# A change to a kernel

A Trainium2 kernel in raw Bass. Each change is traced through the code before it is run; then its result is given, and at the end why.

## The inputs

From the reference program:

~~~python
kernel_name = 'mk_dlrm_tower_d1_rec_r8_f91a1b'
~~~

The reference program's inputs, by name, type and shape:

~~~text
dense_ctx: float32 [2048, 16]
ids: int32 [2048, 39]
tbl_0: float32 [1000, 16]
tbl_1: float32 [1000, 16]
tbl_2: float32 [125000, 16]
tbl_3: float32 [12500, 16]
tbl_4: float32 [12500, 16]
tbl_5: float32 [1000, 16]
tbl_6: float32 [125000, 16]
tbl_7: float32 [12500, 16]
tbl_8: float32 [125000, 16]
tbl_9: float32 [12500, 16]
tbl_10: float32 [1000, 16]
tbl_11: float32 [1250, 16]
tbl_12: float32 [125000, 16]
tbl_13: float32 [125000, 16]
tbl_14: float32 [1000, 16]
tbl_15: float32 [12500, 16]
tbl_16: float32 [125000, 16]
tbl_17: float32 [1000, 16]
tbl_18: float32 [1250, 16]
tbl_19: float32 [1250, 16]
tbl_20: float32 [125000, 16]
tbl_21: float32 [125000, 16]
tbl_22: float32 [12500, 16]
tbl_23: float32 [12500, 16]
tbl_24: float32 [1000, 16]
tbl_25: float32 [1000, 16]
tbl_26: float32 [125000, 16]
tbl_27: float32 [1250, 16]
tbl_28: float32 [125000, 16]
tbl_29: float32 [125000, 16]
tbl_30: float32 [12500, 16]
tbl_31: float32 [12500, 16]
tbl_32: float32 [1000, 16]
tbl_33: float32 [125000, 16]
tbl_34: float32 [1000, 16]
tbl_35: float32 [125000, 16]
tbl_36: float32 [12500, 16]
tbl_37: float32 [1000, 16]
tbl_38: float32 [12500, 16]
W_top1: float32 [272, 512]
b_top1: float32 [512]
W_top2: float32 [512, 256]
b_top2: float32 [256]
W_top3: float32 [256, 1]
L0_rec_W0: float32 [128, 1521]
L0_rec_W1: float32 [128, 4992]
~~~

## The kernel

This version passes the check below.

~~~python
import numpy as np
import concourse.bass as bass
from concourse import mybir
from contextlib import ExitStack
F = 39
D = 16
B = 2048
H = 128
SHIFTS = (F + 1) // 2
PER_TILE = 3
KT = -(-SHIFTS // PER_TILE)
ROWS = PER_TILE * F
TB = 128
TILES = B // TB
CB = 32
COLS = CB * D
CPT = TB // CB
TPI = 2
CPI = CPT * TPI
NB = TB * TPI
ITERS = B // NB
Q = COLS // 128
QB = CB // Q
FO = F + 1
ET = 4
DPB = D // ET
H1, H2 = 512, 256
M1, M2 = H1 // 128, H2 // 128
ET_STEPS = ((2, 4), (2, 5), (2, 6), (3, 0))
MLP1_STEPS = ((6, 0), (6, 1), (6, 2), (6, 4), (6, 5), (6, 6))
MLP2_STEPS = ((7, 1), (7, 2), (7, 3), (7, 4))
MLP3_STEP = (7, 6)
LO_RING = 2
RING = 4
REPS = KT + 1
REP_BANKS = 3
LAYER1 = ((0, 2, 1, 1, 1, 1, 1),) + 3 * ((2, 1, 1, 1, 1, 1, 1),) + ((2, 2, 1, 1, 1, 1, 0),)
def after(engine, semaphore, value):
    if isinstance(value, int) and value <= 0:
        return
    engine.wait_ge(semaphore, value)
def rows_of(k):
    return min(PER_TILE, SHIFTS - k * PER_TILE) * F
def fields_at(c, k):
    if not 1 <= c <= len(LAYER1):
        return range(0)
    first = sum(map(sum, LAYER1[:c - 1])) + sum(LAYER1[c - 1][:k])
    return range(first, first + LAYER1[c - 1][k])
def rep_bank(c, item):
    n = c * REPS + item
    return n % REP_BANKS if n + 1 < CPI * REPS else (n - 2) % REP_BANKS
def rep_before(c, item):
    bank, back = rep_bank(c, item), 0
    while True:
        item -= 1
        if item < 0:
            item, c, back = KT, (c - 1) % CPI, back + 1
        if rep_bank(c, item) == bank:
            return back, item
def chunk_after(it, c):
    return (it, c + 1) if c + 1 < CPI else (it + 1, 0)
def chunk_before(it, c):
    return (it, c - 1) if c else (it - 1, CPI - 1)
def cin_tower(nc, dense_t, ids, tables, w_top1, b_top1, w_top2, b_top2, w_top3, w0, w1,
              select, identity, out):
    f32, f32r, i32 = mybir.dt.float32, mybir.dt.float32r, mybir.dt.int32
    ALU = mybir.AluOpType
    ACT = mybir.ActivationFunctionType
    ctx = ExitStack()
    with ctx:
        def sb(name, shape, dt=f32):
            return ctx.enter_context(nc.sbuf_tensor(name, shape, dt))
        def ps(name, shape, dt=f32):
            return ctx.enter_context(nc.psum_tensor(name, shape, dt))
        def sem(name):
            return ctx.enter_context(nc.semaphore(name))
        SELECTED = ROWS + SHIFTS * F + 2 * FO
        select_r = sb("select_r", [2 * F, SELECTED], f32r)
        ident = sb("ident", [128, 128])
        w0_hi = sb("w0_hi", [ROWS, KT, H], f32r)
        w0_lo = sb("w0_lo", [ROWS, KT, H], f32r)
        w1T = sb("w1T", [H, F, H])
        wt1_cin = sb("wt1_cin", [128, 2, H1])
        wt1_dense = sb("wt1_dense", [D, H1])
        wt2 = sb("wt2", [128, M1, H2])
        wt3 = sb("wt3", [128, M2])
        bias1 = sb("bias1", [128, M1])
        bias2 = sb("bias2", [128, M2])
        ids_sb = [sb(f"ids_sb{n}", [128, F], i32) for n in range(2)]
        e_rows = [sb(f"e_rows{n}", [128, F * D]) for n in range(2)]
        e_parts = sb("e_parts", [128, D, 2, F])
        eT = [sb(f"eT{n}", [2 * F, TB, D], f32r) for n in range(2)]
        e3 = [sb(f"e3_{n}", [ROWS, COLS]) for n in range(2)]
        products = sb("products", [ROWS, RING, COLS])
        product_hi = sb("product_hi", [ROWS, RING, COLS], f32r)
        product_lo = sb("product_lo", [ROWS, LO_RING, COLS], f32r)
        x1 = sb("x1", [H, COLS])
        x1T_hi = sb("x1T_hi", [128, Q, H], f32r)
        x1T_lo = sb("x1T_lo", [128, Q, H], f32r)
        e_cols = sb("e_cols", [128, Q, 2, FO], f32r)
        e_diag = [sb(f"e_diag{n}", [128, QB, Q, 2, FO], f32r) for n in range(2)]
        G = sb("G", [H, FO, 2 * NB])
        staging = G[:, :, :].rearrange("p f b -> p (f b)")
        w0_both = staging[0:ROWS, 0:2 * KT * H].rearrange("p (a k h) -> p a k h", a=2, k=KT)
        w0_sum = w0_both[:, 0, :, :]
        select_f = staging[0:2 * F, 2 * KT * H:2 * KT * H + SELECTED]
        z2 = sb("z2", [H, NB])
        dense_now = sb("dense_now", [D, NB])
        h1 = sb("h1", [128, M1, NB])
        h2 = sb("h2", [128, M2, NB])
        y = sb("y", [1, NB])
        rep_ps = [ps(f"rep_ps{n}", [128, COLS]) for n in range(REP_BANKS)]
        x1_ps = ps("x1_ps", [H, COLS])
        aux_ps = ps("aux_ps", [128, 512])
        g_ps = [ps(f"g_ps{n}", [128, QB * FO]) for n in range(2)]
        mlp_ps = ps("mlp_ps", [128, 2, NB])
        consts_loaded = sem("consts_loaded")
        w0_loaded = sem("w0_loaded")
        w1_loaded = sem("w1_loaded")
        dense_loaded = sem("dense_loaded")
        mlp_loaded = sem("mlp_loaded")
        select_ready = sem("select_ready")
        w0_step = sem("w0_step")
        w0_split = sem("w0_split")
        ids_loaded = [sem(f"ids_loaded{n}") for n in range(2)]
        gathered = [sem(f"gathered{n}") for n in range(2)]
        tiles_begun = sem("tiles_begun")
        e_hi_ready = sem("e_hi_ready")
        split_done = sem("split_done")
        eT_in_ps = sem("eT_in_ps")
        eT_ready = sem("eT_ready")
        e3_in_ps = sem("e3_in_ps")
        e3_ready = sem("e3_ready")
        rep_in_ps = sem("rep_in_ps")
        product_ready = sem("product_ready")
        hi_ready = sem("hi_ready")
        lo_ready = sem("lo_ready")
        contracted = sem("contracted")
        x1_ready = sem("x1_ready")
        e_in_ps = sem("e_in_ps")
        e_cols_ready = sem("e_cols_ready")
        e_diag_ready = sem("e_diag_ready")
        x1T_in_ps = sem("x1T_in_ps")
        x1T_hi_ready = sem("x1T_hi_ready")
        x1T_lo_ready = sem("x1T_lo_ready")
        g_in_ps = sem("g_in_ps")
        e_diag_free = sem("e_diag_free")
        g_ready = sem("g_ready")
        z2_in_ps = sem("z2_in_ps")
        z2_ready = sem("z2_ready")
        h1_in_ps = sem("h1_in_ps")
        h1_ready = sem("h1_ready")
        h2_in_ps = sem("h2_in_ps")
        h2_ready = sem("h2_ready")
        y_in_ps = sem("y_in_ps")
        y_ready = sem("y_ready")
        y_stored = sem("y_stored")
        block = ctx.enter_context(nc.Block())
        @block.sync
        def _(sp):
            for slot in range(TPI):
                sp.dma_start(ids_sb[slot][:, :], ids[slot * TB:(slot + 1) * TB, :]).then_inc(ids_loaded[slot], 16)
            sp.dma_start(ident[:, :], identity).then_inc(consts_loaded, 16)
            sp.dma_start(select_f, select).then_inc(consts_loaded, 16)
            sp.dma_start(w0_both, w0).then_inc(w0_loaded, 16)
            sp.dma_start(w1T[:, :, :], w1).then_inc(w1_loaded, 16)
            sp.dma_start(wt1_cin[:, :, :], w_top1[0:2 * H, :].rearrange("(k p) n -> p k n", p=128)).then_inc(mlp_loaded, 16)
            sp.dma_start(wt1_dense[:, :], w_top1[2 * H:2 * H + D, :]).then_inc(mlp_loaded, 16)
            sp.dma_start(wt2[:, :, :], w_top2.rearrange("(k p) n -> p k n", p=128)).then_inc(mlp_loaded, 16)
            sp.dma_start(wt3[:, :], w_top3).then_inc(mlp_loaded, 16)
            sp.dma_start(bias1[:, :], b_top1).then_inc(mlp_loaded, 16)
            sp.dma_start(bias2[:, :], b_top2).then_inc(mlp_loaded, 16)
            def spread(it, c):
                g = it * CPI + c
                sp.wait_ge(e_cols_ready, g + 1)
                sp.wait_ge(e_diag_free, g + 1)
                for b in range(QB):
                    sp.dma_start(e_diag[c % 2][b * D:(b + 1) * D, b, :, :, :].rearrange("p q a f -> p (q a f)").bitcast(f32),
                                 e_cols[b * D:(b + 1) * D, :, :, :].rearrange("p q a f -> p (q a f)").bitcast(f32)).then_inc(e_diag_ready, 16)
            def load_dense(it):
                after(sp, h1_in_ps, 2 * it)
                sp.dma_start(dense_now[:, :], dense_t[:, bass.ds(it * NB, NB)]).then_inc(dense_loaded, 16)
            def store_y(it):
                sp.wait_ge(y_ready, it + 1)
                sp.dma_start(out.rearrange("b o -> o b")[:, bass.ds(it * NB, NB)], y[:, :]).then_inc(y_stored, 16)
            def body(it, first=False, final=False):
                for c in range(CPI):
                    spread(it, c)
                    if c == 2 and not first:
                        load_dense(it - 1)
                    if c % CPT == 0 and not final:
                        slot = c // CPT
                        sp.wait_ge(gathered[slot], (it + 1) * (16 * F))
                        sp.dma_start(ids_sb[slot][:, :], ids[bass.ds((it + 1) * NB + slot * TB, TB), :]).then_inc(ids_loaded[slot], 16)
                if not first:
                    store_y(it - 1)
            body(0, first=True)
            with sp.Fori(1, ITERS - 1) as it:
                body(it)
            body(ITERS - 1, final=True)
            load_dense(ITERS - 1)
            store_y(ITERS - 1)
            sp.wait_ge(y_stored, 16 * ITERS)
        @block.gpsimd
        def _(pool):
            def body(it):
                for slot in range(TPI):
                    pool.wait_ge(ids_loaded[slot], it * 16 + 16)
                    after(pool, split_done, (it - 1) * TPI + slot + 1)
                    pool.sem_inc(tiles_begun, 1)
                    for f in range(F):
                        nc.gpsimd.indirect_dma_start(
                            out=e_rows[slot][:, f * D:(f + 1) * D], out_offset=None, in_=tables[f],
                            in_offset=bass.IndirectOffsetOnAxis(ap=ids_sb[slot][:, f:f + 1], axis=0),
                        ).then_inc(gathered[slot], 16)
            body(0)
            with pool.Fori(1, ITERS) as it:
                body(it)
        @block.tensor
        def _(pe):
            def columns(c):
                return eT[c // CPT][:, :, :].rearrange("r b d -> r (b d)")[:, c % CPT * COLS:(c % CPT + 1) * COLS]
            def transpose_e(t, n):
                pe.wait_ge(split_done, t + 1)
                after(pe, eT_ready, t * ET + n)
                for m in range(DPB):
                    last = nc.tensor.transpose(aux_ps[0:2 * F, m * TB:(m + 1) * TB],
                                               e_parts[:, n * DPB + m, :, :].rearrange("b q f -> b (q f)"), ident[:, :])
                last.then_inc(eT_in_ps, 1)
            def replicate(it, c, item):
                g = it * CPI + c
                if item == 0 and c % CPT == 0:
                    pe.wait_ge(eT_ready, (it * TPI + c // CPT + 1) * ET)
                back, before = rep_before(c, item)
                if before == 0:
                    after(pe, e3_ready, g - back + 1)
                else:
                    after(pe, product_ready, (g - back) * KT + before)
                bank = rep_ps[rep_bank(c, item)]
                if item == 0:
                    nc.tensor.matmul(bank[0:ROWS, :], select_r[:, 0:ROWS], columns(c), start=True, stop=True).then_inc(e3_in_ps, 1)
                else:
                    rows, at = rows_of(item - 1), item * ROWS
                    nc.tensor.matmul(bank[0:rows, :], select_r[:, at:at + rows], columns(c), start=True, stop=True).then_inc(rep_in_ps, 1)
            def contract(it, c, k):
                g = it * CPI + c
                if k == 0:
                    after(pe, x1_ready, g)
                pe.wait_ge(hi_ready, g * KT + k + 1)
                rows, slot = rows_of(k), (c * KT + k) % RING
                nc.tensor.matmul(x1_ps[:, :], w0_hi[0:rows, k, :], product_hi[0:rows, slot, :], start=(k == 0), stop=False)
                nc.tensor.matmul(x1_ps[:, :], w0_lo[0:rows, k, :], product_hi[0:rows, slot, :], start=False, stop=False)
                pe.wait_ge(lo_ready, g * KT + k + 1)
                last = nc.tensor.matmul(x1_ps[:, :], w0_hi[0:rows, k, :], product_lo[0:rows, (c * KT + k) % LO_RING, :],
                                        start=False, stop=(k == KT - 1))
                last.then_inc(contracted, 1)
            def spread_e(it, c):
                after(pe, x1T_lo_ready, it * CPI + c)
                for q in range(Q):
                    last = nc.tensor.matmul(aux_ps[:, q * 2 * FO:(q + 1) * 2 * FO], columns(c)[:, q * 128:(q + 1) * 128],
                                            select_r[:, ROWS + SHIFTS * F:SELECTED], start=True, stop=True)
                last.then_inc(e_in_ps, 1)
            def transpose_x1(it, c, final=False):
                g = it * CPI + c
                pe.wait_ge(x1_ready, g + 1)
                pe.wait_ge(e_cols_ready, g + 1)
                if (c % CPT, 0) == (2, 0) and not final:
                    pe.wait_ge(eT_ready, (it * TPI + c // CPT + 2) * ET)
                for q in range(Q):
                    last = nc.tensor.transpose(aux_ps[:, q * 128:(q + 1) * 128], x1[:, q * 128:(q + 1) * 128], ident[:, :])
                last.then_inc(x1T_in_ps, 1)
            def make_g(it, c, q):
                g = it * CPI + c
                if q == 0:
                    pe.wait_ge(x1T_hi_ready, g + 1)
                    pe.wait_ge(x1T_lo_ready, g + 1)
                    pe.wait_ge(e_diag_ready, (g + 1) * (16 * QB))
                after(pe, g_ready, Q * g + q - 1)
                for n, (x, part) in enumerate(((x1T_hi, 0), (x1T_hi, 1), (x1T_lo, 0))):
                    last = nc.tensor.matmul(g_ps[q % 2][:, :], x[:, q, :], e_diag[c % 2][:, :, q, part, :],
                                            start=(n == 0), stop=(n == 2))
                last.then_inc(e_diag_free if q == Q - 1 else g_in_ps, 1)
            def layer1(it, fields):
                for j in fields:
                    if j == 0:
                        pe.wait_ge(g_ready, Q * CPI * (it + 1))
                        after(pe, y_ready, it)
                    last = nc.tensor.matmul(mlp_ps[:, 0, :], w1T[:, j, :], G[:, j, bass.ds(it % 2 * NB, NB)],
                                            start=(j == 0), stop=(j == F - 1))
                    if j == F - 1:
                        last.then_inc(z2_in_ps, 1)
            def mlp1(it, third):
                if third == 0:
                    pe.wait_ge(z2_ready, it + 1)
                    pe.wait_ge(dense_loaded, 16 * (it + 1))
                if third == 3:
                    pe.wait_ge(h1_ready, it * M1 + 2)
                operands = ((wt1_cin[:, 0, :], G[:, F, bass.ds(it % 2 * NB, NB)]), (wt1_dense[:, :], dense_now[:, :]),
                            (wt1_cin[:, 1, :], z2[:, :]))
                for n in (2 * third, 2 * third + 1):
                    m, part = n // 3, n % 3
                    weights, x = operands[part]
                    last = nc.tensor.matmul(mlp_ps[:, m % 2, :], weights[:, m * 128:(m + 1) * 128], x,
                                            start=(part == 0), stop=(part == 2))
                if third % 3 == 2:
                    last.then_inc(h1_in_ps, 1)
            def mlp2(it, quarter):
                if quarter == 0:
                    pe.wait_ge(h1_ready, (it + 1) * M1)
                for n in (2 * quarter, 2 * quarter + 1):
                    m, k = n // M1, n % M1
                    last = nc.tensor.matmul(mlp_ps[:, m, :], wt2[:, k, m * 128:(m + 1) * 128], h1[:, k, :],
                                            start=(k == 0), stop=(k == M1 - 1))
                if quarter == 3:
                    last.then_inc(h2_in_ps, 1)
            def mlp3(it):
                pe.wait_ge(h2_ready, (it + 1) * M2)
                for k in range(M2):
                    last = nc.tensor.matmul(mlp_ps[0:1, 0, :], wt3[:, k:k + 1], h2[:, k, :], start=(k == 0), stop=(k == M2 - 1))
                last.then_inc(y_in_ps, 1)
            def chunk(it, c, first=False, final=False):
                has_last = not (first and c == 0)
                has_next = not (final and c == CPI - 1)
                next_tile = it * TPI + c // CPT + 1
                makes_eT = not (final and c >= CPT)
                last = chunk_before(it, c)
                for k in range(KT):
                    for item in ((k + 5, k + 6) if k == KT - 1 else (k + 5,)):
                        if item < REPS:
                            replicate(it, c, item)
                        elif has_next:
                            replicate(*chunk_after(it, c), item - REPS)
                    if makes_eT and (c % CPT, k) in ET_STEPS:
                        if (c % CPT, k) == ET_STEPS[0]:
                            pe.wait_ge(e_cols_ready, it * CPI + c + 1)
                        transpose_e(next_tile, ET_STEPS.index((c % CPT, k)))
                    if has_last:
                        if k == 1:
                            transpose_x1(*last, final and c >= CPT)
                        if k >= KT - Q:
                            make_g(*last, k - (KT - Q))
                    if k == 3:
                        spread_e(it, c)
                    if not first:
                        layer1(it - 1, fields_at(c, k))
                        if (c, k) in MLP1_STEPS:
                            mlp1(it - 1, MLP1_STEPS.index((c, k)))
                        if (c, k) in MLP2_STEPS:
                            mlp2(it - 1, MLP2_STEPS.index((c, k)))
                        if (c, k) == MLP3_STEP:
                            mlp3(it - 1)
                    contract(it, c, k)
            pe.wait_ge(consts_loaded, 32)
            for n in range(ET):
                transpose_e(0, n)
            pe.wait_ge(select_ready, 1)
            pe.wait_ge(w0_split, 2)
            for item in range(5):
                replicate(0, 0, item)
            for c in range(CPI):
                chunk(0, c, first=True)
            pe.wait_ge(w1_loaded, 16)
            pe.wait_ge(mlp_loaded, 6 * 16)
            with pe.Fori(1, ITERS - 1) as it:
                for c in range(CPI):
                    chunk(it, c)
            end = ITERS - 1
            for c in range(CPI):
                chunk(end, c, final=True)
            transpose_x1(end, CPI - 1)
            for q in range(Q):
                make_g(end, CPI - 1, q)
            layer1(end, range(F))
            for n in range(len(MLP1_STEPS)):
                mlp1(end, n)
            for n in range(len(MLP2_STEPS)):
                mlp2(end, n)
            mlp3(end)
        @block.scalar
        def _(act):
            def copy_eT(slot, t, n):
                act.wait_ge(eT_in_ps, t * ET + n + 1)
                nc.scalar.copy(eT[slot][:, :, n * DPB:(n + 1) * DPB].rearrange("r b d -> r d b"),
                               aux_ps[0:2 * F, :].rearrange("r (d b) -> r d b", b=TB)).then_inc(eT_ready, 1)
            def copy_e3(it, c):
                act.wait_ge(e3_in_ps, it * CPI + c + 1)
                nc.scalar.copy(e3[c % 2][:, :], rep_ps[rep_bank(c, 0)][0:ROWS, :]).then_inc(e3_ready, 1)
            def round_product(it, c, k):
                g = it * CPI + c
                act.wait_ge(product_ready, g * KT + k + 1)
                after(act, contracted, g * KT + k + 1 - RING)
                n, rows = c * KT + k, rows_of(k)
                nc.scalar.copy(product_hi[0:rows, n % RING, :], products[0:rows, n % RING, :]).then_inc(hi_ready, 1)
            def copy_x1(it, c):
                act.wait_ge(contracted, (it * CPI + c + 1) * KT)
                nc.scalar.copy(x1[:, :], x1_ps[:, :]).then_inc(x1_ready, 1)
            def round_x1T(it, c):
                act.wait_ge(x1T_in_ps, it * CPI + c + 1)
                nc.scalar.copy(x1T_hi[:, :, :].rearrange("p q i -> p (q i)"), aux_ps[:, :]).then_inc(x1T_hi_ready, 1)
            def copy_g(it, c, q):
                if q == Q - 1:
                    act.wait_ge(e_diag_free, it * CPI + c + 3)
                else:
                    act.wait_ge(g_in_ps, (it * CPI + c) * (Q - 1) + q + 1)
                nc.scalar.copy(G[:, :, bass.ds(it % 2 * NB + c * CB + q * QB, QB)].rearrange("i f b -> i b f"),
                               g_ps[q % 2][:, :].rearrange("i (b f) -> i b f", f=FO)).then_inc(g_ready, 1)
            def copy_z2(it):
                act.wait_ge(z2_in_ps, it + 1)
                nc.scalar.copy(z2[:, :], mlp_ps[:, 0, :]).then_inc(z2_ready, 1)
            def relu1(it, pair):
                act.wait_ge(h1_in_ps, it * 2 + pair + 1)
                for m in (2 * pair, 2 * pair + 1):
                    nc.scalar.activation(h1[:, m, :], mlp_ps[:, m % 2, :], ACT.Relu, bias=bias1[:, m:m + 1]).then_inc(h1_ready, 1)
            def relu2(it):
                act.wait_ge(h2_in_ps, it + 1)
                for m in range(M2):
                    nc.scalar.activation(h2[:, m, :], mlp_ps[:, m, :], ACT.Relu, bias=bias2[:, m:m + 1]).then_inc(h2_ready, 1)
            def copy_y(it):
                act.wait_ge(y_in_ps, it + 1)
                after(act, y_stored, 16 * it)
                nc.scalar.copy(y[:, :], mlp_ps[0:1, 0, :]).then_inc(y_ready, 1)
            def chunk(it, c, first=False, final=False):
                has_last = not (first and c == 0)
                has_next = not (final and c == CPI - 1)
                next_tile = it * TPI + c // CPT + 1
                makes_eT = not (final and c >= CPT)
                last = chunk_before(it, c)
                for k in range(KT):
                    if k + 1 < KT:
                        round_product(it, c, k + 1)
                    elif has_next:
                        round_product(*chunk_after(it, c), 0)
                    if k == 0 and has_last:
                        copy_x1(*last)
                    if k == KT - 4 and has_next:
                        copy_e3(*chunk_after(it, c))
                    c1, k1 = (c, k - 1) if k else (c - 1, KT - 1)
                    if makes_eT and (c % CPT, k) in ET_STEPS:
                        copy_eT((c // CPT + 1) % TPI, next_tile, ET_STEPS.index((c % CPT, k)))
                    if k > KT - Q and has_last:
                        copy_g(*last, k1 - (KT - Q))
                    if k == 0 and not (first and c <= 1):
                        copy_g(*chunk_before(*last), Q - 1)
                    if not first and c1 >= 0:
                        if len(fields_at(c1, k1)) and fields_at(c1, k1)[-1] == F - 1:
                            copy_z2(it - 1)
                        if (c1, k1) in MLP1_STEPS[2::3]:
                            relu1(it - 1, MLP1_STEPS[2::3].index((c1, k1)))
                        if (c1, k1) == MLP2_STEPS[-1]:
                            relu2(it - 1)
                    if k == 1 and has_last:
                        round_x1T(*last)
                    if (c, k) == MLP3_STEP and not first:
                        copy_y(it - 1)
            for n in range(ET):
                copy_eT(0, 0, n)
            act.wait_ge(mlp_loaded, 6 * 16)
            copy_e3(0, 0)
            round_product(0, 0, 0)
            for c in range(CPI):
                chunk(0, c, first=True)
            with act.Fori(1, ITERS - 1) as it:
                for c in range(CPI):
                    chunk(it, c)
            end = ITERS - 1
            for c in range(CPI):
                chunk(end, c, final=True)
            copy_x1(end, CPI - 1)
            copy_g(end, CPI - 2, Q - 1)
            round_x1T(end, CPI - 1)
            for q in range(Q):
                copy_g(end, CPI - 1, q)
            copy_z2(end)
            for pair in range(M1 // 2):
                relu1(end, pair)
            relu2(end)
            copy_y(end)
        @block.vector
        def _(dve):
            dve.wait_ge(consts_loaded, 32)
            nc.vector.tensor_copy(select_r[:, :], select_f).then_inc(select_ready, 1)
            for n in range(2):
                nc.vector.memset(e_diag[n][:, :, :, :, :].bitcast(f32), 0.0).then_inc(e_diag_free, 1)
            nc.vector.memset(e_cols[:, :, 0, F].bitcast(f32), 1.0)
            nc.vector.memset(e_cols[:, :, 1, F].bitcast(f32), 0.0)
            dve.wait_ge(w0_loaded, 16)
            nc.vector.memset(w0_both[0:F, 1, 0, :], 0.0).then_inc(w0_step, 1)
            dve.wait_ge(w0_step, 1)
            nc.vector.tensor_tensor(w0_sum, w0_sum, w0_both[:, 1, :, :], ALU.add).then_inc(w0_step, 1)
            dve.wait_ge(w0_step, 2)
            nc.vector.tensor_copy(w0_hi[:, :, :], w0_sum).then_inc(w0_split, 1)
            dve.wait_ge(w0_split, 1)
            nc.vector.tensor_tensor(w0_lo[:, :, :], w0_sum, w0_hi[:, :, :].bitcast(f32), ALU.subtract).then_inc(w0_split, 1)
            def split_hi(t, it, slot):
                dve.wait_ge(gathered[slot], (it + 1) * (16 * F))
                after(dve, eT_in_ps, ET * t)
                nc.vector.tensor_copy(e_parts[:, :, 0, :].bitcast(f32r),
                                      e_rows[slot][:, :].rearrange("b (f d) -> b d f", d=D)).then_inc(e_hi_ready, 1)
            def split_lo(t, slot):
                dve.wait_ge(e_hi_ready, t + 1)
                nc.vector.tensor_tensor(e_parts[:, :, 1, :], e_rows[slot][:, :].rearrange("b (f d) -> b d f", d=D),
                                        e_parts[:, :, 0, :], ALU.subtract).then_inc(split_done, 1)
            def multiply(it, c, k):
                g = it * CPI + c
                n, rows = c * KT + k, rows_of(k)
                if k == 0:
                    dve.wait_ge(e3_ready, g + 1)
                dve.wait_ge(rep_in_ps, g * KT + k + 1)
                nc.vector.tensor_tensor(products[0:rows, n % RING, :], rep_ps[rep_bank(c, k + 1)][0:rows, :],
                                        e3[c % 2][0:rows, :], ALU.mult).then_inc(product_ready, 1)
            def lower_part(it, c, k):
                g = it * CPI + c
                n, rows = c * KT + k, rows_of(k)
                dve.wait_ge(hi_ready, g * KT + k + 1)
                after(dve, contracted, g * KT + k + 1 - LO_RING)
                nc.vector.tensor_tensor(product_lo[0:rows, n % LO_RING, :], products[0:rows, n % RING, :],
                                        product_hi[0:rows, n % RING, :].bitcast(f32), ALU.subtract).then_inc(lo_ready, 1)
            def copy_e(it, c):
                g = it * CPI + c
                dve.wait_ge(e_in_ps, g + 1)
                after(dve, e_diag_ready, g * (16 * QB))
                nc.vector.tensor_copy(e_cols[:, :, :, 0:F], aux_ps[:, 0:Q * 2 * FO].rearrange("p (q a f) -> p q a f", a=2, f=FO)[:, :, :, 0:F]).then_inc(e_cols_ready, 1)
            def lower_x1T(it, c):
                dve.wait_ge(x1T_hi_ready, it * CPI + c + 1)
                nc.vector.tensor_tensor(x1T_lo[:, :, :].rearrange("p q i -> p (q i)"), aux_ps[:, :],
                                        x1T_hi[:, :, :].rearrange("p q i -> p (q i)").bitcast(f32),
                                        ALU.subtract).then_inc(x1T_lo_ready, 1)
            def chunk(it, c, first=False, final=False):
                has_last = not (first and c == 0)
                has_next = not (final and c == CPI - 1)
                last = chunk_before(it, c)
                for k in range(KT):
                    if k + 1 < KT:
                        multiply(it, c, k + 1)
                    elif has_next:
                        multiply(*chunk_after(it, c), 0)
                    lower_part(it, c, k)
                    if k == 4:
                        copy_e(it, c)
                    if k == 2 and has_last:
                        lower_x1T(*last)
                    if c == 1 and k == 4:
                        split_hi(it * TPI + 1, it, 1)
                    if c == 1 and k == 6:
                        split_lo(it * TPI + 1, 1)
                    if c == CPT + 1 and k == 4 and not final:
                        split_hi(it * TPI + 2, it + 1, 0)
                    if c == CPT + 1 and k == 6 and not final:
                        split_lo(it * TPI + 2, 0)
            split_hi(0, 0, 0)
            split_lo(0, 0)
            multiply(0, 0, 0)
            for c in range(CPI):
                chunk(0, c, first=True)
            with dve.Fori(1, ITERS - 1) as it:
                for c in range(CPI):
                    chunk(it, c)
            end = ITERS - 1
            for c in range(CPI):
                chunk(end, c, final=True)
            lower_x1T(end, CPI - 1)
_INS = ["dense_ctx", "ids"] + [f"tbl_{f}" for f in range(F)] + [
    "W_top1", "b_top1", "W_top2", "b_top2", "W_top3", "L0_rec_W0", "L0_rec_W1"]
def _constants():
    copies = np.zeros((2, F, ROWS + SHIFTS * F), np.float32)
    for j in range(F):
        for s in range(PER_TILE):
            copies[:, j, s * F + j] = 1.0
        for s in range(SHIFTS):
            copies[:, (j + s) % F, ROWS + s * F + j] = 1.0
    parts = np.zeros((2, F, 2, FO), np.float32)
    for part in range(2):
        parts[part, np.arange(F), part, np.arange(F)] = 1.0
    select = np.concatenate([copies.reshape(2 * F, -1), parts.reshape(2 * F, -1)], axis=1)
    return {"select": select, "identity": np.eye(128, dtype=np.float32)}
def kernel(**inputs):
    import concourse.bacc as _bacc
    from concourse.bass_utils import run_bass_kernel_spmd as _run
    nc = _bacc.Bacc("TRN2", target_bir_lowering=False, num_devices=1)
    arrays, aps = {}, {}
    given = {name: np.ascontiguousarray(inputs[name]) for name in _INS}
    given.update(_constants())
    w0 = given["L0_rec_W0"].reshape(H, F, F)
    j = np.tile(np.arange(F), KT * PER_TILE)
    k = (j + np.repeat(np.arange(KT * PER_TILE), F)) % F
    both = np.stack([w0[:, j, k], w0[:, k, j]])
    given["L0_rec_W0"] = np.ascontiguousarray(both.reshape(2, H, KT, ROWS).transpose(3, 0, 2, 1))
    given["L0_rec_W1"] = np.ascontiguousarray(given["L0_rec_W1"].reshape(H, H, F).transpose(1, 2, 0))
    given["dense_ctx"] = np.ascontiguousarray(given["dense_ctx"].T)
    for name in ("b_top1", "b_top2", "W_top3"):
        given[name] = np.ascontiguousarray(given[name].reshape(-1, 128).T)
    for name, a in given.items():
        arrays[f"in_{name}_dram"] = a
        aps[name] = nc.dram_tensor(f"in_{name}_dram", a.shape, mybir.dt.from_np(a.dtype), kind="ExternalInput").ap()
    out = nc.dram_tensor("out_0_dram", (B, 1), mybir.dt.float32, kind="ExternalOutput").ap()
    cin_tower(nc, aps["dense_ctx"], aps["ids"], [aps[f"tbl_{f}"] for f in range(F)], aps["W_top1"], aps["b_top1"],
              aps["W_top2"], aps["b_top2"], aps["W_top3"], aps["L0_rec_W0"], aps["L0_rec_W1"],
              aps["select"], aps["identity"], out)
    r = _run(nc, [arrays], core_ids=[0])
    return r.results[0]["out_0_dram"]
~~~

## The check

Each version is built for the chip and then run in the instruction-level simulator with its race detector on. The run must end, and the outputs must be finite and agree with the reference within bounds. A version can fail by a data race, a semaphore race, a deadlock, NaN or inf, wrong values, a read of memory that it has not written, or a refusal by the build. The simulator fills memory that was never written with NaN and refuses most reads of bytes that still belong to an earlier tile.

## Change 1, to the kernel above

~~~diff
--- before.py
+++ after.py
@@ -26,7 +26,7 @@
 DPB = D // ET
 H1, H2 = 512, 256
 M1, M2 = H1 // 128, H2 // 128
-ET_STEPS = ((2, 4), (2, 5), (2, 6), (3, 0))
+ET_STEPS = ((2, 3), (2, 4), (2, 5), (2, 6))
 MLP1_STEPS = ((6, 0), (6, 1), (6, 2), (6, 4), (6, 5), (6, 6))
 MLP2_STEPS = ((7, 1), (7, 2), (7, 3), (7, 4))
 MLP3_STEP = (7, 6)
@@ -39,6 +39,8 @@
     if isinstance(value, int) and value <= 0:
         return
     engine.wait_ge(semaphore, value)
+def snapped(engine, value):
+    return value if isinstance(value, int) else engine.snap(value)
 def rows_of(k):
     return min(PER_TILE, SHIFTS - k * PER_TILE) * F
 def fields_at(c, k):
@@ -62,7 +64,7 @@
 def chunk_before(it, c):
     return (it, c - 1) if c else (it - 1, CPI - 1)
 def cin_tower(nc, dense_t, ids, tables, w_top1, b_top1, w_top2, b_top2, w_top3, w0, w1,
-              select, identity, out):
+              select, identity, e_scratch, out):
     f32, f32r, i32 = mybir.dt.float32, mybir.dt.float32r, mybir.dt.int32
     ALU = mybir.AluOpType
     ACT = mybir.ActivationFunctionType
@@ -74,8 +76,8 @@
             return ctx.enter_context(nc.psum_tensor(name, shape, dt))
         def sem(name):
             return ctx.enter_context(nc.semaphore(name))
-        SELECTED = ROWS + SHIFTS * F + 2 * FO
-        select_r = sb("select_r", [2 * F, SELECTED], f32r)
+        SELECTED = ROWS + SHIFTS * F
+        select_r = sb("select_r", [2 * FO, SELECTED], f32r)
         ident = sb("ident", [128, 128])
         w0_hi = sb("w0_hi", [ROWS, KT, H], f32r)
         w0_lo = sb("w0_lo", [ROWS, KT, H], f32r)
@@ -88,8 +90,8 @@
         bias2 = sb("bias2", [128, M2])
         ids_sb = [sb(f"ids_sb{n}", [128, F], i32) for n in range(2)]
         e_rows = [sb(f"e_rows{n}", [128, F * D]) for n in range(2)]
-        e_parts = sb("e_parts", [128, D, 2, F])
-        eT = [sb(f"eT{n}", [2 * F, TB, D], f32r) for n in range(2)]
+        e_parts = sb("e_parts", [128, D, 2, FO])
+        eT = [sb(f"eT{n}", [2 * FO, TB, D], f32r) for n in range(2)]
         e3 = [sb(f"e3_{n}", [ROWS, COLS]) for n in range(2)]
         products = sb("products", [ROWS, RING, COLS])
         product_hi = sb("product_hi", [ROWS, RING, COLS], f32r)
@@ -97,13 +99,12 @@
         x1 = sb("x1", [H, COLS])
         x1T_hi = sb("x1T_hi", [128, Q, H], f32r)
         x1T_lo = sb("x1T_lo", [128, Q, H], f32r)
-        e_cols = sb("e_cols", [128, Q, 2, FO], f32r)
         e_diag = [sb(f"e_diag{n}", [128, QB, Q, 2, FO], f32r) for n in range(2)]
         G = sb("G", [H, FO, 2 * NB])
         staging = G[:, :, :].rearrange("p f b -> p (f b)")
         w0_both = staging[0:ROWS, 0:2 * KT * H].rearrange("p (a k h) -> p a k h", a=2, k=KT)
         w0_sum = w0_both[:, 0, :, :]
-        select_f = staging[0:2 * F, 2 * KT * H:2 * KT * H + SELECTED]
+        select_f = staging[0:2 * FO, 2 * KT * H:2 * KT * H + SELECTED]
         z2 = sb("z2", [H, NB])
         dense_now = sb("dense_now", [D, NB])
         h1 = sb("h1", [128, M1, NB])
@@ -137,8 +138,7 @@
         lo_ready = sem("lo_ready")
         contracted = sem("contracted")
         x1_ready = sem("x1_ready")
-        e_in_ps = sem("e_in_ps")
-        e_cols_ready = sem("e_cols_ready")
+        e_stored = sem("e_stored")
         e_diag_ready = sem("e_diag_ready")
         x1T_in_ps = sem("x1T_in_ps")
         x1T_hi_ready = sem("x1T_hi_ready")
@@ -170,13 +170,19 @@
             sp.dma_start(wt3[:, :], w_top3).then_inc(mlp_loaded, 16)
             sp.dma_start(bias1[:, :], b_top1).then_inc(mlp_loaded, 16)
             sp.dma_start(bias2[:, :], b_top2).then_inc(mlp_loaded, 16)
+            def store_parts(t, first_row):
+                sp.wait_ge(split_done, t + 1)
+                sp.dma_start(e_scratch[first_row, :, :], e_parts[:, :, :, :].rearrange("b d q f -> b d (q f)")).then_inc(e_stored, 16)
             def spread(it, c):
                 g = it * CPI + c
-                sp.wait_ge(e_cols_ready, g + 1)
-                sp.wait_ge(e_diag_free, g + 1)
+                free_now, first_row = snapped(sp, g + 1), snapped(sp, it * NB + c * CB)
+                if c % CPT == 0:
+                    sp.wait_ge(e_stored, (it * TPI + c // CPT + 1) * 16)
+                sp.wait_ge(e_diag_free, free_now)
+                rows = e_scratch[bass.ds(first_row, CB), :, :].rearrange("(q b) d x -> b d q x", b=QB)
                 for b in range(QB):
-                    sp.dma_start(e_diag[c % 2][b * D:(b + 1) * D, b, :, :, :].rearrange("p q a f -> p (q a f)").bitcast(f32),
-                                 e_cols[b * D:(b + 1) * D, :, :, :].rearrange("p q a f -> p (q a f)").bitcast(f32)).then_inc(e_diag_ready, 16)
+                    sp.dma_start(e_diag[c % 2][b * D:(b + 1) * D, b, :, :, :].rearrange("p q a f -> p q (a f)").bitcast(f32),
+                                 rows[b]).then_inc(e_diag_ready, 16)
             def load_dense(it):
                 after(sp, h1_in_ps, 2 * it)
                 sp.dma_start(dense_now[:, :], dense_t[:, bass.ds(it * NB, NB)]).then_inc(dense_loaded, 16)
@@ -186,6 +192,8 @@
             def body(it, first=False, final=False):
                 for c in range(CPI):
                     spread(it, c)
+                    if c % CPT == 1 and not (final and c >= CPT):
+                        store_parts(it * TPI + c // CPT + 1, bass.ds(it * NB + (c // CPT + 1) * TB, TB))
                     if c == 2 and not first:
                         load_dense(it - 1)
                     if c % CPT == 0 and not final:
@@ -194,6 +202,7 @@
                         sp.dma_start(ids_sb[slot][:, :], ids[bass.ds((it + 1) * NB + slot * TB, TB), :]).then_inc(ids_loaded[slot], 16)
                 if not first:
                     store_y(it - 1)
+            store_parts(0, slice(0, TB))
             body(0, first=True)
             with sp.Fori(1, ITERS - 1) as it:
                 body(it)
@@ -224,7 +233,7 @@
                 pe.wait_ge(split_done, t + 1)
                 after(pe, eT_ready, t * ET + n)
                 for m in range(DPB):
-                    last = nc.tensor.transpose(aux_ps[0:2 * F, m * TB:(m + 1) * TB],
+                    last = nc.tensor.transpose(aux_ps[0:2 * FO, m * TB:(m + 1) * TB],
                                                e_parts[:, n * DPB + m, :, :].rearrange("b q f -> b (q f)"), ident[:, :])
                 last.then_inc(eT_in_ps, 1)
             def replicate(it, c, item):
@@ -254,16 +263,10 @@
                 last = nc.tensor.matmul(x1_ps[:, :], w0_hi[0:rows, k, :], product_lo[0:rows, (c * KT + k) % LO_RING, :],
                                         start=False, stop=(k == KT - 1))
                 last.then_inc(contracted, 1)
-            def spread_e(it, c):
-                after(pe, x1T_lo_ready, it * CPI + c)
-                for q in range(Q):
-                    last = nc.tensor.matmul(aux_ps[:, q * 2 * FO:(q + 1) * 2 * FO], columns(c)[:, q * 128:(q + 1) * 128],
-                                            select_r[:, ROWS + SHIFTS * F:SELECTED], start=True, stop=True)
-                last.then_inc(e_in_ps, 1)
             def transpose_x1(it, c, final=False):
                 g = it * CPI + c
                 pe.wait_ge(x1_ready, g + 1)
-                pe.wait_ge(e_cols_ready, g + 1)
+                after(pe, x1T_lo_ready, g)
                 if (c % CPT, 0) == (2, 0) and not final:
                     pe.wait_ge(eT_ready, (it * TPI + c // CPT + 2) * ET)
                 for q in range(Q):
@@ -332,15 +335,13 @@
                             replicate(*chunk_after(it, c), item - REPS)
                     if makes_eT and (c % CPT, k) in ET_STEPS:
                         if (c % CPT, k) == ET_STEPS[0]:
-                            pe.wait_ge(e_cols_ready, it * CPI + c + 1)
+                            after(pe, x1T_lo_ready, it * CPI + c)
                         transpose_e(next_tile, ET_STEPS.index((c % CPT, k)))
                     if has_last:
                         if k == 1:
                             transpose_x1(*last, final and c >= CPT)
                         if k >= KT - Q:
                             make_g(*last, k - (KT - Q))
-                    if k == 3:
-                        spread_e(it, c)
                     if not first:
                         layer1(it - 1, fields_at(c, k))
                         if (c, k) in MLP1_STEPS:
@@ -381,7 +382,7 @@
             def copy_eT(slot, t, n):
                 act.wait_ge(eT_in_ps, t * ET + n + 1)
                 nc.scalar.copy(eT[slot][:, :, n * DPB:(n + 1) * DPB].rearrange("r b d -> r d b"),
-                               aux_ps[0:2 * F, :].rearrange("r (d b) -> r d b", b=TB)).then_inc(eT_ready, 1)
+                               aux_ps[0:2 * FO, :].rearrange("r (d b) -> r d b", b=TB)).then_inc(eT_ready, 1)
             def copy_e3(it, c):
                 act.wait_ge(e3_in_ps, it * CPI + c + 1)
                 nc.scalar.copy(e3[c % 2][:, :], rep_ps[rep_bank(c, 0)][0:ROWS, :]).then_inc(e3_ready, 1)
@@ -481,8 +482,8 @@
             nc.vector.tensor_copy(select_r[:, :], select_f).then_inc(select_ready, 1)
             for n in range(2):
                 nc.vector.memset(e_diag[n][:, :, :, :, :].bitcast(f32), 0.0).then_inc(e_diag_free, 1)
-            nc.vector.memset(e_cols[:, :, 0, F].bitcast(f32), 1.0)
-            nc.vector.memset(e_cols[:, :, 1, F].bitcast(f32), 0.0)
+            nc.vector.memset(e_parts[:, :, 0, F], 1.0)
+            nc.vector.memset(e_parts[:, :, 1, F], 0.0)
             dve.wait_ge(w0_loaded, 16)
             nc.vector.memset(w0_both[0:F, 1, 0, :], 0.0).then_inc(w0_step, 1)
             dve.wait_ge(w0_step, 1)
@@ -494,12 +495,13 @@
             def split_hi(t, it, slot):
                 dve.wait_ge(gathered[slot], (it + 1) * (16 * F))
                 after(dve, eT_in_ps, ET * t)
-                nc.vector.tensor_copy(e_parts[:, :, 0, :].bitcast(f32r),
+                after(dve, e_stored, 16 * t)
+                nc.vector.tensor_copy(e_parts[:, :, 0, 0:F].bitcast(f32r),
                                       e_rows[slot][:, :].rearrange("b (f d) -> b d f", d=D)).then_inc(e_hi_ready, 1)
             def split_lo(t, slot):
                 dve.wait_ge(e_hi_ready, t + 1)
-                nc.vector.tensor_tensor(e_parts[:, :, 1, :], e_rows[slot][:, :].rearrange("b (f d) -> b d f", d=D),
-                                        e_parts[:, :, 0, :], ALU.subtract).then_inc(split_done, 1)
+                nc.vector.tensor_tensor(e_parts[:, :, 1, 0:F], e_rows[slot][:, :].rearrange("b (f d) -> b d f", d=D),
+                                        e_parts[:, :, 0, 0:F], ALU.subtract).then_inc(split_done, 1)
             def multiply(it, c, k):
                 g = it * CPI + c
                 n, rows = c * KT + k, rows_of(k)
@@ -515,11 +517,6 @@
                 after(dve, contracted, g * KT + k + 1 - LO_RING)
                 nc.vector.tensor_tensor(product_lo[0:rows, n % LO_RING, :], products[0:rows, n % RING, :],
                                         product_hi[0:rows, n % RING, :].bitcast(f32), ALU.subtract).then_inc(lo_ready, 1)
-            def copy_e(it, c):
-                g = it * CPI + c
-                dve.wait_ge(e_in_ps, g + 1)
-                after(dve, e_diag_ready, g * (16 * QB))
-                nc.vector.tensor_copy(e_cols[:, :, :, 0:F], aux_ps[:, 0:Q * 2 * FO].rearrange("p (q a f) -> p q a f", a=2, f=FO)[:, :, :, 0:F]).then_inc(e_cols_ready, 1)
             def lower_x1T(it, c):
                 dve.wait_ge(x1T_hi_ready, it * CPI + c + 1)
                 nc.vector.tensor_tensor(x1T_lo[:, :, :].rearrange("p q i -> p (q i)"), aux_ps[:, :],
@@ -535,8 +532,6 @@
                     elif has_next:
                         multiply(*chunk_after(it, c), 0)
                     lower_part(it, c, k)
-                    if k == 4:
-                        copy_e(it, c)
                     if k == 2 and has_last:
                         lower_x1T(*last)
                     if c == 1 and k == 4:
@@ -562,17 +557,13 @@
 _INS = ["dense_ctx", "ids"] + [f"tbl_{f}" for f in range(F)] + [
     "W_top1", "b_top1", "W_top2", "b_top2", "W_top3", "L0_rec_W0", "L0_rec_W1"]
 def _constants():
-    copies = np.zeros((2, F, ROWS + SHIFTS * F), np.float32)
+    copies = np.zeros((2, FO, ROWS + SHIFTS * F), np.float32)
     for j in range(F):
         for s in range(PER_TILE):
             copies[:, j, s * F + j] = 1.0
         for s in range(SHIFTS):
             copies[:, (j + s) % F, ROWS + s * F + j] = 1.0
-    parts = np.zeros((2, F, 2, FO), np.float32)
-    for part in range(2):
-        parts[part, np.arange(F), part, np.arange(F)] = 1.0
-    select = np.concatenate([copies.reshape(2 * F, -1), parts.reshape(2 * F, -1)], axis=1)
-    return {"select": select, "identity": np.eye(128, dtype=np.float32)}
+    return {"select": copies.reshape(2 * FO, -1), "identity": np.eye(128, dtype=np.float32)}
 def kernel(**inputs):
     import concourse.bacc as _bacc
     from concourse.bass_utils import run_bass_kernel_spmd as _run
@@ -593,8 +584,9 @@
         arrays[f"in_{name}_dram"] = a
         aps[name] = nc.dram_tensor(f"in_{name}_dram", a.shape, mybir.dt.from_np(a.dtype), kind="ExternalInput").ap()
     out = nc.dram_tensor("out_0_dram", (B, 1), mybir.dt.float32, kind="ExternalOutput").ap()
+    e_scratch = nc.dram_tensor("e_scratch", (B, D, 2 * FO), mybir.dt.float32, kind="Internal").ap()
     cin_tower(nc, aps["dense_ctx"], aps["ids"], [aps[f"tbl_{f}"] for f in range(F)], aps["W_top1"], aps["b_top1"],
               aps["W_top2"], aps["b_top2"], aps["W_top3"], aps["L0_rec_W0"], aps["L0_rec_W1"],
-              aps["select"], aps["identity"], out)
+              aps["select"], aps["identity"], e_scratch, out)
     r = _run(nc, [arrays], core_ids=[0])
     return r.results[0]["out_0_dram"]
~~~

### Trace

1. The hunks, in order.
- `ET_STEPS` moves to (2,3)..(2,6). It sets when PE and ACT use `aux_ps` for the next tile.
- `snapped` is new, and `cin_tower` gains `e_scratch`.
- `SELECTED` becomes 117+780=897. `select_r`, `e_parts`, `eT` and `select_f` go from 78 to 80 rows or columns.
- `e_cols`, `e_in_ps` and `e_cols_ready` are removed. `e_stored` is added.
- SP gains `store_parts`. `spread` now reads DRAM and waits on `e_stored` and `e_diag_free`.
- PE loses `spread_e`. `transpose_x1` and the first `transpose_e` wait on `x1T_lo_ready`.
- DVE memsets `e_parts[..., F]`, `split_hi` waits on `e_stored`, and `copy_e` is removed.
- The host-side select matrix changes, and an Internal DRAM tensor of (2048,16,80) is added.

2. Constants: KT=7, REPS=8, CPT=4, CPI=8, Q=4, QB=8, NB=256, ITERS=8. The last select slice is `at`=819 with rows 78, ending at 897, which is in range. Staging takes 1792+897 of G's 20480 elements. Row 39 of each half of `copies` is zero, so the constant columns in `eT` add nothing to `replicate`. Shapes and values close here.

3. Who writes `e_parts` columns 39 and 79? The two DVE memsets do, queued before `split_hi(0, 0, 0)`. The first readers are `transpose_e(0, n)` and `store_parts(0, ...)`, both behind `split_done` ≥ 1, which is raised by a later DVE instruction. The Trainium skill gives VectorE a strict FIFO queue, and the later instruction waits on its own predecessor through `e_hi_ready`. The bytes are written first.

4. Is the layout in DRAM right? `e_scratch[row, d, (q f)]` takes contiguous runs of 80. For `spread`, the row is `it * NB + c * CB`: it=0,c=0 gives 0; it=3,c=5 gives 928; it=7,c=7 gives 2016, ending at 2048. `"(q b) d x -> b d q x"` with b=8 maps row q*8+b to partition b*16+d, which is the old column order. The destination for each b is 16 partitions by 4 by 80, and the source matches. The lo half is no longer rounded by the `eT` copy, a difference at most in its own last bits. Values agree.

5. Could a scratch row be read before it is stored? Tile t is stored at c=1 or c=5 of the tile before: `it*TPI + c//CPT + 1` is 1 at it=0,c=1 and 2 at it=0,c=5. The row start is 128*t. At c%4==0, `sp.wait_ge(e_stored, (it * TPI + c // CPT + 1) * 16)` asks for 16, 32, 48, and so on. Only one store is in flight at a time, because tile t+1's store follows the wait for tile t on the same sequencer. That semaphore is sound.

6. Overwriting of `e_parts`: `split_hi` for t waits for `eT_in_ps` 4t and `e_stored` 16t, so both readers of tile t-1 have finished. At t=1 these are 4 and 16. At t=15 they are 60 and 240. That hazard closes.

7. `aux_ps` in chunk 2 of it=0: PE transposes x1 of chunk 1 at k=1. ACT rounds it at its k=1 and DVE subtracts at k=2. PE at k=3 waits `x1T_lo_ready` ≥ 2, exactly that subtraction. `transpose_e` n=1 at k=4 waits for `eT_ready` 5, raised by ACT's copy at k=3. Chunk 3 k=1 waits for `eT_ready` 8 before `transpose_x1`. No two engines meet in the bank. In the first trip, replicate item 0 waits `eT_ready` 4 and covers the prologue.

8. Does this order lock up? ACT at (2,3) first runs `round_product` for k=4, needing one contraction of this chunk, already done. Then it runs `copy_e3` for chunk 3, whose replicate PE issues at k=3 before `transpose_e`. DVE's `lower_x1T` at k=2 needs only ACT's k=1. SP's store at c=1 blocks until DVE's (1,6), and `spread` of chunk 2 is not needed until chunk 3's `make_g`. No cycle appears.

9. `eT` overwrite: chunk 2 writes slot 1, last read by chunk 7 of the trip before. Chunk 6 writes slot 0 when chunk 7's replicates use slot 1. `eT_in_ps` comes after those matmuls, and the Trainium skill's TensorE page says matmuls complete in program order. Closed.

10. Now the waits that went with `copy_e`. The old chain was `after(dve, e_diag_ready, g * (16 * QB))` before `e_cols_ready` g+1, then `sp.wait_ge(e_cols_ready, g + 1)`. So the eight DMAs of `spread` g were issued only after all 128*g earlier increments had arrived. Both lines are gone. What holds `spread` g+1 back now?

11. In `spread` itself only `sp.wait_ge(e_diag_free, free_now)`, plus `e_stored` at c%4==0. By hand at it=0: the two DVE memsets bring `e_diag_free` to 2, before `split_done` reaches 1. SP passes the value 1 for g=0 and issues eight DMAs into `e_diag[0]`. It then waits `gathered[0]` ≥ 624, already true since tile 0 was split, and issues an ids load on another semaphore. For g=1 it asks for `e_diag_free` ≥ 2, already true, and issues eight DMAs into `e_diag[1]` on the same `e_diag_ready`. No SP wait on `e_diag_ready` exists. Sixteen DMAs, worth 256, can be in flight.

12. The consumer: `pe.wait_ge(e_diag_ready, (g + 1) * (16 * QB))` asks for 128 at g=0. Could other increments meet it? The Trainium skill's DMA page says completion is not FIFO per issuing engine, and that with two DMAs in flight on one semaphore a threshold for the earlier can pass on the later one's engine completions. So 128 can consist of some increments of group 1 with group 0 incomplete, and `make_g(0, 0, 0)` then has nothing ordering it after the last write to `e_diag[0]`.

13. Does a middle trip close it? For g=10, `spread` 11 asks for `e_diag_free` ≥ 12, which is `make_g` 9 finished. That implies `e_diag_ready` reached 1280, groups 0 to 9, but says nothing of group 10. Groups 10 and 11 may overlap while PE waits for 1408. In the last trip g=62 and 63 stand the same way. The e_stored wait at c%4==0 concerns a different DMA. The suspicion stays open on every pair.

14. Overwriting `e_diag` itself is safe: group g+1 needs `make_g` g-1, the last reader of that parity. The other DMA semaphores keep one consumer threshold per outstanding batch: `gathered` and `ids_loaded` are per slot, and `mlp_loaded` is awaited only at its full 96.

15. Weighing: layout, scratch ordering, `aux_ps` and progress all close. The one fault is `e_diag_ready`, shared by two overlapping `spread` groups, first at g=0 and g=1, where issue is back to back. Real timing would often finish group 0 well before `make_g` at chunk 1, so values would probably be right. A detector judging by order rather than by time would report a wait that different increments can meet. The remaining doubt is whether it treats DMAs of one queue as completing in order. The forecast is a semaphore race.

Verdict before the run: it fails with a semaphore race (chance of passing: 30 in 100).

### Result

The version failed with a semaphore race.

~~~text
SemaphoreRace: PE (I-1276) waits for semaphore $126 e_diag_ready >= 128, which can be met by SP (I-68) (incremented it to 16), SP (I-69) (incremented it to 32), SP (I-70) (incremented it to 48), SP (I-71) (incremented it to 64), SP (I-72) (incremented it to 80), SP (I-73) (incremented it to 96), SP (I-74) (incremented it to 112), SP (I-75) (incremented it to 128) and also by SP (I-79) (incremented it to 144), SP (I-80) (incremented it to 160), SP (I-81) (incremented it to 176), SP (I-82) (incremented it to 192), SP (I-83) (incremented it to 208), SP (I-84) (incremented it to 224), SP (I-85) (incremented it to 240), SP (I-86) (incremented it to 256): on hardware the wait may pass after either.
~~~

## Trying a fix

Steps 11 and 12 found this: I-68 to I-75 are `spread` 0, I-79 to I-86 are `spread` 1, and PE's I-1276 is `make_g(0, 0, 0)` waiting for 128. A repair must count each parity of `e_diag` separately, which keeps two groups in flight.

~~~diff
--- before.py
+++ after.py
@@ -140,5 +140,5 @@
         x1_ready = sem("x1_ready")
         e_stored = sem("e_stored")
-        e_diag_ready = sem("e_diag_ready")
+        e_diag_ready = [sem(f"e_diag_ready{n}") for n in range(2)]
         x1T_in_ps = sem("x1T_in_ps")
         x1T_hi_ready = sem("x1T_hi_ready")
@@ -183,5 +183,5 @@
                 for b in range(QB):
                     sp.dma_start(e_diag[c % 2][b * D:(b + 1) * D, b, :, :, :].rearrange("p q a f -> p q (a f)").bitcast(f32),
-                                 rows[b]).then_inc(e_diag_ready, 16)
+                                 rows[b]).then_inc(e_diag_ready[c % 2], 16)
             def load_dense(it):
                 after(sp, h1_in_ps, 2 * it)
@@ -278,5 +278,5 @@
                     pe.wait_ge(x1T_hi_ready, g + 1)
                     pe.wait_ge(x1T_lo_ready, g + 1)
-                    pe.wait_ge(e_diag_ready, (g + 1) * (16 * QB))
+                    pe.wait_ge(e_diag_ready[c % 2], (it * (CPI // 2) + c // 2 + 1) * (16 * QB))
                 after(pe, g_ready, Q * g + q - 1)
                 for n, (x, part) in enumerate(((x1T_hi, 0), (x1T_hi, 1), (x1T_lo, 0))):
~~~

On either semaphore, group g+2 is issued only after `e_diag_free` reaches g+3, so after `make_g` g, whose wait counted all of group g. No uncounted increment can meet that wait. Thresholds run from 128 to 4096 per parity; CPI is even, so `c % 2` stays the parity of g. One semaphore is added. The main risk is a second fault hidden so far in the scratch round trip or the `aux_ps` order, though both recount as closed. Chance of passing: 87 in 100.

The patched version passed the check.

The run passed and confirms the predicted closing; no second fault showed, and the patched version was not run on a chip. The patch cures the fault: each `e_diag_ready` semaphore holds one group whose count PE must see whole before that parity is issued again. Two groups may still be in flight, so no overlap is given up; the price is one semaphore. The try's "must" is too strong: an SP wait for `e_diag_ready` at 128 times g before `spread` g would also close the race on one semaphore, but with only one group in flight. The printed code shows no other place to mend.

## Why change 1 failed

The rule that decides the case lies behind the message: an increment that a wait does not count, and that could meet it in place of a counted one, must be ordered after that wait, or after the increments that the wait counts. The increments of `spread` 1 are ordered after neither. The Trainium skill's DMA page gives the reason on the chip: completion is not FIFO per issuing engine, and two in-flight DMAs on one semaphore were seen leaving stale data. A chip can therefore be harmed; the failing version was not run on one.

Before the change, `after(dve, e_diag_ready, g * (16 * QB))` in `copy_e`, followed by `sp.wait_ge(e_cols_ready, g + 1)`, let group g be issued only after all earlier groups had arrived.

The trace in hindsight. The forecast was right, by the real cause. Steps 10 to 12 decided it: the removed chain, the two groups free to issue at once, and the threshold 128. Step 11's "already true since tile 0 was split" holds, because SP's `store_parts` wait on `split_done` 1 implies `gathered[0]` 624. Its "Sixteen DMAs, worth 256, can be in flight" counts those on `e_diag_ready` and is right as such. Step 13 reads 1280 as "groups 0 to 9", which is too strong: group 10 can be issued after `make_g` 8 and help fill that count, the same slip once more. Step 14's "Overwriting `e_diag` itself is safe" is too strong for the changed version: `make_g` g-1 is the last reader, but its wait can pass before group g-1 has landed, so late writes of group g-1 are not ordered before those of group g+1. The patch closes this too. The result settles step 15's doubt for this wait: the checker does not take the increments of `spread` 0 and `spread` 1, issued on one queue, as landing in order. Step 4's remark on the lo half rested on no printed number. The patched version's pass shows that the outputs agree within the bounds, but does not test that remark by itself.

To carry over. When a staging copy is removed from a double-buffered DMA path, list the completion waits deleted with it and check whether a later batch on the same semaphore can now raise it while ordered neither after the consumer's wait nor after the increments that the wait counts.
